# A change to a kernel

A Trainium2 kernel in raw Bass. Each change is traced through the code before it is run; then its result is given, and at the end why.

## The inputs

From the reference program:

~~~python
kernel_name = 'mk_gnn_resnorm_d2_gnn_r8_3890a3'
~~~

The reference program's inputs, by name, type and shape:

~~~text
x: float32 [6250, 64]
src: int32 [200000]
dst: int32 [200000]
edge_attr_16: float32 [200000, 16]
edge_type_8: int32 [200000]
L0_gnn_msg_w: float32 [3, 144, 64]
L0_gnn_msg_b: float32 [3, 64]
L0_gnn_upd_w: float32 [3, 128, 64]
L0_gnn_upd_b: float32 [3, 64]
L1_gnn_bases1: float32 [4, 64, 64]
L1_gnn_coef1: float32 [8, 4]
L1_gnn_wself1: float32 [64, 64]
L1_gnn_bias1: float32 [64]
L1_gnn_bases2: float32 [4, 64, 64]
L1_gnn_coef2: float32 [8, 4]
L1_gnn_wself2: float32 [64, 64]
L1_gnn_bias2: float32 [64]
~~~

## The kernel

This version passes the check below. Parts that the changes do not touch are left out, as marked.

~~~python
import concourse.bass as bass
from concourse import mybir
from contextlib import ExitStack
F32 = mybir.dt.float32
BF16 = mybir.dt.bfloat16
I32 = mybir.dt.int32
ALU = mybir.AluOpType
ACT = mybir.ActivationFunctionType
AX = mybir.AxisListType
P = 128
D = 64
TILES = 8
CHUNK = P * TILES
BUFFERS = 4
GROUP = 7
SPLIT = 4
EPS = 1e-5
def gnn_kernel(nc, xT, x_rows, src, dst, etype, dst_rows, edge_attr,
               msg_w, msg_b, upd_w, upd_b,
               bases1, coef1, wself1, bias1, bases2, coef2, wself2, bias2, out):
    NP = xT.shape[1]
    NW = NP // P
    NG = NW // GROUP
    NCH = edge_attr.shape[0]
    NE = edge_attr.shape[1] // TILES
    LAYERS = msg_w.shape[0]
    RLAYERS = 2
    NB, NR = coef1.shape[1], coef1.shape[0]
    PAIRS = NCH // 2
    QUADS = NCH // BUFFERS
    GN = GROUP * P
    SEG = PAIRS // NG
    assert SEG > 3
    READY_STEPS = 5 + NG
    HALF = [(0, SPLIT), (SPLIT, GROUP)]
    NORM_STEPS = 13
    LATE = 3 + LAYERS + 4 * RLAYERS
    LOADED = 16 * (4 + 3 * LAYERS)
    ds = bass.ds
    with ExitStack() as ctx:
        def sb(name, shape, dt):
            return ctx.enter_context(nc.sbuf_tensor(name, shape, dt))
        def pb(name, shape, dt=F32):
            return ctx.enter_context(nc.psum_tensor(name, shape, dt))
        def sem(name):
            return ctx.enter_context(nc.semaphore(name))
        msg_table = [nc.dram_tensor(f"msg_table{h}", [NP, D], F32).ap() for h in range(2)]
        rel_table = [nc.dram_tensor(f"rel_table{h}", [NP * NR, D], F32).ap() for h in range(2)]
        range_dram = nc.dram_tensor("range_dram", [NCH, 2], I32).ap()
        base_dram = nc.dram_tensor("base_dram", [NCH], F32).ap()
# ... lines 51 to 55 left out
        extreme = sb("extreme", [PAIRS, 2, 2], I32)
        window_range = sb("window_range", [PAIRS, 2, 2], I32)
        window_base = sb("window_base", [PAIRS, 2], F32)
# ... lines 59 to 73 left out
        xaT = sb("xaT", [P, NP], F32)
        a3 = sb("a3", [P, NW, 3 * D], BF16)
        b_rows = sb("b_rows", [P, NW, D], F32)
        agg = sb("agg", [P, NW, D], F32)
        xres = sb("xres", [P, NW, D], F32)
        w_ij_all = sb("w_ij_all", [D, LAYERS, 2 * D], F32)
        w_e_diag = sb("w_e_diag", [TILES * NE, LAYERS, TILES * D], F32)
        b_msg = sb("b_msg", [1, LAYERS, GROUP, D], F32)
        ones = sb("ones", [1, P], F32)
        w_upd_all = sb("w_upd_all", [P, LAYERS, D], F32)
        b_upd_all = sb("b_upd_all", [D, LAYERS], F32)
        w_ij = sb("w_ij", [D, 2 * D], F32)
        w_upd = sb("w_upd", [P, D], F32)
        b_upd = sb("b_upd", [D, 1], F32)
        bases = sb("bases", [D, RLAYERS, NB, D], F32)
# ... lines 89 to 100 left out
        m3 = [sb(f"m3_{q}", [P, TILES, 3 * D], BF16) for q in range(2)]
        part = sb("part", [P, D], F32)
        x_part = sb("x_part", [P, D], F32)
        stage_T = sb("stage_T", [D, GN], F32)
        stage_rows = sb("stage_rows", [P, GROUP, D], F32)
        a_rest = sb("a_rest", [P, GROUP, D], F32)
        rel_buffer = sb("rel_buffer", [P, GROUP, NR * D], F32)
        rel_rows = [rel_buffer[:, k, :] for k in range(GROUP)]
        chunk_dst = rel_buffer[0:PAIRS, :, :].rearrange("p k d -> p (k d)")[:, 0:2 * CHUNK].bitcast(I32) \
# ... lines 110 to 118 left out
        pre = [pb(f"pre{q}", [P, TILES * D]) for q in range(2)]
        sums = [pb(f"sums{q}", [P, TILES * D]) for q in range(2)]
        x_sums = pb("x_sums", [P, TILES * D])
        col_ps = pb("col_ps", [P, P])
        T_ps = [pre[0][:, :], hotT_ps[:, :, :].rearrange("p a b -> p (a b)").bitcast(F32)]
        upd_ps = [sums[1][:, :], x_hotT_ps[:, :, :].rearrange("p a b -> p (a b)").bitcast(F32)]
        rows_ps = x_sums[:, 0:GROUP * D].rearrange("p (w d) -> p w d", d=D)
        a_ps = pre[0][:, 0:GROUP * D].rearrange("p (w d) -> p w d", d=D)
        rel_ps = [T_ps[0], T_ps[1], upd_ps[0]]
        loaded = sem("loaded")
        late_loaded = sem("late_loaded")
# ... lines 130 to 133 left out
        const_pool = sem("const_pool")
        setup_dve = sem("setup_dve")
        def chunk_sems(k):
            names = ["hot_built", "rows_ready", "z_done", "hi_done", "rest_done", "mid_done", "lo_done", "sums_done",
                     "part_done", "agg_added", "hotT_done", "hotT_copied", "pre_done",
                     "xa_rel", "xa_built", "xa_T", "xa_copied", "xb_rel", "xb_built", "xb_sums", "xb_part", "xb_added"]
            s = {n: sem(f"{k}_{n}") for n in names}
            s["attr_loaded"] = [sem(f"{k}_attr_loaded{q}") for q in range(2)]
            for n in ["idx_loaded", "gathered"]:
                s[n] = [sem(f"{k}_{n}{b}") for b in range(BUFFERS)]
            return s
        M = chunk_sems("msg")
        R = chunk_sems("rel")
        agg_zeroed = sem("agg_zeroed")
        xT_staged = sem("xT_staged")
        b_done = sem("b_done")
        ab_done = sem("ab_done")
        b_copied = sem("b_copied")
        a_hi = sem("a_hi")
        a_rested = sem("a_rested")
        a_mid = sem("a_mid")
        a_lo = sem("a_lo")
        x_kept = sem("x_kept")
# ... lines 157 to 181 left out
        def pipeline(eng, rnd, ahead, cycle, end=None, front=None, ranges=True, steps=(), settle=None):
            STEPS = len(steps)
            def at(step, i, k, win):
                step(rnd * NCH + 2 * i + k, rnd * PAIRS + i + k // 2, k % 2, 2 * i + k, win)
# ... lines 186 to 196 left out
            def pair(i):
                whole(i, 1)
                whole(i, 2)
# ... lines 200 to 224 left out
        def flag(eng, of, most):
            return nc.values_load_multi_w_load_instructions(
                of, engines=(eng.engine,), min_val=0, max_val=most,
                skip_runtime_bounds_check_because="the kernel worked it out")[1][0]
        def count_in(eng, name):
            reg = eng.alloc_register(name)
            eng.reg_mov(reg, 0)
            return reg
        def settled(eng, S, visits):
            def settle(n):
                k = eng.snap(visits, min_val=0)
                eng.wait_ge(S["xb_added"], k + 1)
                carry_wait(eng)
                eng.wait_ge(S["agg_added"], n + 3)
                carry_wait(eng)
            return settle
        def carry_wait(eng):
            eng.sem_inc(carried, 1)
        def windows(eng, c, count):
            return nc.values_load_multi_w_load_instructions(
                range_row[0:1, ds(2 * c, 2 * count)], engines=(eng.engine,), min_val=0, max_val=NW - 1,
                skip_runtime_bounds_check_because="the destinations are nodes")[1]
        @block.sync
        def _(sp):
            sp.dma_start(chunk_dst[:, :, :], dst_rows.rearrange("(p a) e -> p a e", a=2)).then_inc(loaded, 16)
            sp.dma_start(dst_sb[:, :], dst).then_inc(loaded, 16)
            sp.dma_start(xaT[0:D, :], xT).then_inc(loaded, 16)
            sp.dma_start(src_sb[:, :], src).then_inc(loaded, 16)
            for l in range(LAYERS):
                sp.dma_start(w_ij_all[:, l, 0:D], msg_w[l, 0:D, :]).then_inc(loaded, 16)
                sp.dma_start(w_ij_all[:, l, D:], msg_w[l, D:2 * D, :]).then_inc(loaded, 16)
            for l in range(LAYERS):
                sp.dma_start(b_msg[:, l, :, :], msg_b[l:l + 1, :].unsqueeze(1).to_broadcast([1, GROUP, D])
                             ).then_inc(loaded, 16)
            sp.wait_ge(const_pool, 1)
            for u in range(TILES):
                sp.dma_start(w_e_diag[u * NE:(u + 1) * NE, :, u * D:(u + 1) * D],
                             msg_w[:, 2 * D:2 * D + NE, :].rearrange("l i o -> i l o")).then_inc(diag_loaded, 16)
            late = [(w_upd_all[:, :, :], upd_w.rearrange("l i o -> i l o")),
                    (rel_sb[:, :], etype),
# ... lines 265 to 282 left out
            def load_indices(S, c, b, rows):
                sp.dma_start(idx[b][:, :], rows[:, ds(c * TILES, TILES)]).then_inc(S["idx_loaded"][b], 16)
            def load_attributes(c, n, q):
                sp.wait_ge(M["pre_done"], n + 1)
                sp.dma_start(attr[q][:, :], edge_attr[ds(c, 1), :, :].rearrange("a f e -> (a f) e")
                             ).then_inc(M["attr_loaded"][q], 16)
            def chunks(S, rnd, rows, following):
                def gathered(i, b):
                    sp.wait_ge(S["gathered"][b], 16 * TILES * (rnd * QUADS + i + 1))
                    sp.sem_inc(S["rows_ready"], 1)
# ... lines 293 to 318 left out
            chunks(R, RLAYERS - 1, rel_sb, None)
            sp.wait_ge(out_stored, 16 * NG)
        @block.gpsimd
        def _(pool):
            pool.memset(w_e_diag[:, :, :], 0.0).then_inc(const_pool, 1)
            pool.iota(col_id[:, :], [[1, P]], base=0, channel_multiplier=0).then_inc(const_pool, 1)
            pool.memset(ones[:, :], 1.0).then_inc(const_pool, 1)
            pool.memset(ident_f[:, :], 0.0).then_inc(const_pool, 1)
            pool.memset(eps_col[:, :], EPS).then_inc(const_pool, 1)
            pool.wait_ge(const_pool, 5)
            pool.affine_select(ident_f[:, :], ident_f[:, :], [[-1, P]], ALU.not_equal, 1.0, base=0,
                               channel_multiplier=1).then_inc(const_pool, 1)
            pool.iota(start_id[:, :], [[P, NW]], base=0, channel_multiplier=0).then_inc(const_pool, 1)
            pool.iota(group_end[:, :], [[GROUP, NG]], base=GROUP, channel_multiplier=0).then_inc(const_pool, 1)
            pool.iota(group_id[:, :], [[1, NG]], base=0, channel_multiplier=0).then_inc(const_pool, 1)
            def gather(S, table, rnd, i, b, used):
                pool.wait_ge(S["idx_loaded"][b], 16 * (rnd * QUADS + i + 1))
                pool.wait_ge(S[used], rnd * NCH + BUFFERS * i + b + 1)
                carry_wait(pool)
                for u in range(TILES):
                    pool.indirect_dma_start(gath[:, b * TILES + u, :], None, table,
                                            bass.IndirectOffsetOnAxis(ap=idx[b][:, u:u + 1], axis=0)
                                            ).then_inc(S["gathered"][b], 16)
            for l in range(LAYERS):
                pool.wait_ge(msg_stored, 16 * NG * (l + 1))
                with pool.Fori(0, QUADS) as i:
                    for b in range(BUFFERS):
                        gather(M, msg_table[l % 2], l, i, b, "z_done")
            for r in range(RLAYERS):
                pool.wait_ge(rel_stored, 16 * NW * (r + 1))
                with pool.Fori(0, QUADS) as i:
                    for b in range(BUFFERS):
                        gather(R, rel_table[r % 2], r, i, b, "rest_done")
        @block.scalar
        def _(act):
            visits = act.alloc_register("act_visits")
            act.reg_mov(visits, 0)
            act.sem_inc(M["hotT_copied"], 1)
            updates, norms, rels = (count_in(act, "act_" + name) for name in ("updates", "norms", "rels"))
            def msg_ahead(n, m, q, c, win):
                w0, w1 = win[0]
                act.wait_ge(M["hotT_done"], n + 1)
                act.activation(hotT[:, :, :], hotT_ps[:, :, :], ACT.Copy).then_inc(M["hotT_copied"], 1)
                with act.If(w0 < w1):
                    with act.Fori(w0, w1):
                        k = act.snap(visits, min_val=0)
                        act.wait_ge(M["xa_T"], k + 2)
                        act.activation(x_hotT[:, :, :], x_hotT_ps[:, :, :], ACT.Copy).then_inc(M["xa_copied"], 1)
                        act.reg_add(visits, visits, 1)
            def msg_front(n, m, q, c, win):
                z = pre[q][:, :].rearrange("p (u d) -> p u d", d=D)
                act.wait_ge(M["z_done"], n + BUFFERS + 1)
                act.wait_ge(M["sums_done"], n + 1)
                act.activation(m3[q][:, :, 0:D], z, ACT.Relu).then_inc(M["hi_done"], 1)
            def msg_cycle(n, m, q, c, win):
                z = pre[q][:, :].rearrange("p (u d) -> p u d", d=D)
                act.wait_ge(M["rest_done"], n + 1)
                act.activation(m3[q][:, :, D:2 * D], z, ACT.Copy).then_inc(M["mid_done"], 1)
            def msg_tables(l, t, j):
                act.wait_ge(b_done, t + 1)
                act.activation(b_rows[:, ds(j * GROUP, GROUP), :], rows_ps, ACT.Copy).then_inc(b_copied, 1)
                act.wait_ge(b_copied, t + 1)
                def store(h):
                    act.dma_start(msg_table[h][ds(j * GN, GN), :].rearrange("(w p) d -> p w d", p=P),
                                  b_rows[:, ds(j * GROUP, GROUP), :]).then_inc(msg_stored, 16)
                if l is None:
                    store(0)
                else:
                    for h in range(2):
                        with act.If(l % 2 < 1 if h == 0 else l % 2 > 0):
                            store(h)
                act.wait_ge(ab_done, t + 2)
                act.activation(a3[:, ds(j * GROUP, GROUP), 0:D], a_ps, ACT.Copy).then_inc(a_hi, 1)
                act.wait_ge(a_rested, t + 1)
                act.activation(a3[:, ds(j * GROUP, GROUP), D:2 * D], a_rest[:, :, :], ACT.Copy).then_inc(a_mid, 1)
            def update(t, j):
                for s, (a, b) in enumerate(HALF):
                    act.wait_ge(aggT_done, 2 * t + s + 1)
                    act.activation(xaT[D:2 * D, ds(j * GN + a * P, (b - a) * P)],
                                   T_ps[s][0:D, 0:(b - a) * P], ACT.Copy).then_inc(aggT_copied, 1)
                for s, (a, b) in enumerate(HALF):
                    act.wait_ge(upd_done, 2 * t + s + 1)
                    act.activation(stage_T[:, a * P:b * P], upd_ps[s][0:D, 0:(b - a) * P],
                                   ACT.Relu, bias=b_upd[:, :]).then_inc(x_updated, 1)
            def root(t):
                act.wait_ge(var_done, t + 1)
                act.activation(rstd[:, :], var[:, :], ACT.Sqrt, bias=eps_col[:, :]).then_inc(std_done, 1)
            act.wait_ge(loaded, LOADED)
            with act.Fori(0, NG) as j:
                act.wait_ge(ab_done, j + 1)
                act.activation(stage_T[:, :], xaT[0:D, ds(j * GN, GN)], ACT.Copy).then_inc(xT_staged, 1)
                msg_tables(None, j, j)
            act.wait_ge(late_loaded, 16 * LATE)
            act.wait_ge(ready_made, READY_STEPS)
            def set_weights(l):
                act.wait_ge(ab_done, (l + 1) * NG + 1)
                act.activation(w_upd[:, :], w_upd_all[:, ds(l, 1), :].rearrange("p a d -> p (a d)"),
                               ACT.Copy).then_inc(weights_set, 1)
                act.activation(b_upd[:, :], b_upd_all[:, ds(l, 1)], ACT.Copy).then_inc(weights_set, 1)
            def update_step(l, j):
                t = act.snap(updates, min_val=0)
                update(t, j)
                msg_tables(l + 1, t + NG, j)
                act.reg_add(updates, updates, 1)
            def norm_step(j):
                t = act.snap(norms, min_val=0)
                update(t + (LAYERS - 1) * NG, j)
                root(t)
                act.reg_add(norms, norms, 1)
            def rel_step(r, j, s):
                t = act.snap(rels, min_val=0)
                if s == 0:
                    for x, (a, b) in enumerate(HALF):
                        act.wait_ge(hT_done, 2 * t + x + 1)
                        act.activation(stage_T[:, a * P:b * P], T_ps[x][0:D, 0:(b - a) * P],
                                       ACT.Copy).then_inc(hT_copied, 1)
                    with act.If(t > 0):
                        act.wait_ge(rel_stored, t * GROUP * 16)
                        carry_wait(act)
                for k in range(*HALF[s]):
                    act.wait_ge(rel_done, t * GROUP + k + 1)
# ... lines 440 to 453 left out
            def rel_ahead(n, m, q, c, win):
                pass
            def rel_cycle(n, m, q, c, win):
                act.wait_ge(R["rows_ready"], n + 1)
                act.wait_ge(R["sums_done"], n + 1)
                act.activation(m3[q][:, :, 0:D], gath[:, ds((c % BUFFERS) * TILES, TILES), :], ACT.Copy).then_inc(R["hi_done"], 1)
                act.wait_ge(R["rest_done"], n + BUFFERS + 1)
                act.activation(m3[q][:, :, D:2 * D], pre[q][:, :].rearrange("p (u d) -> p u d", d=D),
                               ACT.Copy).then_inc(R["mid_done"], 1)
            def last_step(j):
                t = act.snap(norms, min_val=0)
                root(t)
                act.wait_ge(norm, NORM_STEPS * (t + 1))
                act.dma_start(out[ds(j * GN, GN), :].rearrange("(w p) d -> p w d", p=P),
                              xres[:, ds(j * GROUP, GROUP), :]).then_inc(out_stored, 16)
                act.reg_add(norms, norms, 1)
# ... lines 470 to 474 left out
        def _(pe):
# ... lines 476 to 481 left out
            pe.sem_inc(R["sums_done"], 2)
            pe.sem_inc(M["pre_done"], 2)
            pe.sem_inc(M["xa_T"], 1)
            pe.sem_inc(ab_done, 1)
            updates, norms, rels = (count_in(pe, "pe_" + name) for name in ("updates", "norms", "rels"))
            def transposes(to, of):
                for u in range(TILES):
                    last = nc.tensor.transpose(to[:, u, :], of[:, u, :], ident_b[:, :])
                return last
            def expand(to, of, w, stop):
                for u in range(TILES):
                    for k in range(3):
                        last = nc.tensor.matmul(to[:, u * D:(u + 1) * D], of[:, u, :],
                                                a3[:, ds(w, 1), k * D:(k + 1) * D].rearrange("p a d -> p (a d)"),
                                                start=False, stop=stop and k == 2 and u == TILES - 1)
                return last
            def sum_up(to, hots, parts):
                for u in range(TILES):
                    last = nc.tensor.matmul(to[:, 0:3 * D], hots[:, u, :], parts[:, u, :],
                                            start=u == 0, stop=u == TILES - 1)
                return last
            def msg_ahead(l, n, m, q, c, win):
                w0, w1 = win[0]
                pe.wait_ge(M["attr_loaded"][q], 16 * (m + 1))
                pe.wait_ge(M["lo_done"], n + 1)
                nc.tensor.matmul(pre[q][:, :], attr[q][:, :],
                                 w_e_diag[:, ds(l, 1), :].rearrange("p a d -> p (a d)"), start=True, stop=False)
                pe.wait_ge(M["hot_built"], n + 1)
                pe.wait_ge(M["hotT_copied"], n + 1)
                transposes(hotT_ps, hot[q]).then_inc(M["hotT_done"], 1)
                with pe.If(w0 < w1):
                    with pe.Fori(w0, w1) as w:
                        k = pe.snap(visits_a, min_val=0)
                        pe.wait_ge(M["xa_built"], k + 1)
                        transposes(x_hotT_ps, x_hotA).then_inc(M["xa_T"], 1)
                        pe.wait_ge(M["xa_copied"], k + 1)
                        expand(pre[q], x_hotT, w + 1, False)
                        pe.reg_add(visits_a, visits_a, 1)
                pe.wait_ge(M["hotT_copied"], n + 2)
                expand(pre[q], hotT, w0, True).then_inc(M["pre_done"], 1)
# ... lines 522 to 534 left out
            def rel_ahead(n, m, q, c, win):
                pe.wait_ge(R["hot_built"], n + 1)
                carry_wait(pe)
            def msg_tables(t, weights, bias):
                for w in range(GROUP):
                    last = nc.tensor.matmul(x_sums[:, w * D:(w + 1) * D], stage_T[:, w * P:(w + 1) * P],
                                            weights[:, D:2 * D], start=True, stop=True)
                last.then_inc(b_done, 1)
                nc.tensor.matmul(pre[0][:, 0:GROUP * D], ones[:, :], bias, start=True, stop=False)
                for w in range(GROUP):
                    last = nc.tensor.matmul(pre[0][:, w * D:(w + 1) * D], stage_T[:, w * P:(w + 1) * P],
                                            weights[:, 0:D], start=False, stop=w == GROUP - 1)
                last.then_inc(ab_done, 1)
                pe.wait_ge(b_copied, t + 1)
                pe.wait_ge(a_lo, t + 2)
            def transpose_rows(done):
                for s, (a, b) in enumerate(HALF):
                    for w in range(a, b):
                        last = nc.tensor.transpose(T_ps[s][0:D, (w - a) * P:(w - a + 1) * P],
                                                   stage_rows[:, w, :], ident_f[:, :])
                    last.then_inc(done, 1)
            def update(t, j):
                pe.wait_ge(agg_staged, t + 1)
                carry_wait(pe)
                transpose_rows(aggT_done)
                for s, (a, b) in enumerate(HALF):
                    pe.wait_ge(aggT_copied, 2 * t + s + 1)
                    nc.tensor.matmul(upd_ps[s][0:D, 0:(b - a) * P], w_upd[:, :],
                                     xaT[:, ds(j * GN + a * P, (b - a) * P)],
                                     start=True, stop=True).then_inc(upd_done, 1)
                pe.wait_ge(x_updated, 2 * t + 2)
            def update_step(l, j):
                t = pe.snap(updates, min_val=0)
                update(t, j)
                msg_tables(t + NG, w_ij, b_msg[:, ds(l + 1, 1), :, :].rearrange("p a w d -> p (a w d)"))
                pe.wait_ge(x_kept, t + 1)
                carry_wait(pe)
                pe.reg_add(updates, updates, 1)
            def norm_step(j):
                t = pe.snap(norms, min_val=0)
                update(t + (LAYERS - 1) * NG, j)
                carry_wait(pe)
                for w in range(GROUP):
                    last = nc.tensor.transpose(x_sums[:, w * D:(w + 1) * D], stage_T[:, w * P:(w + 1) * P],
                                               ident_f[0:D, 0:D])
                last.then_inc(x3_rows, 1)
                pe.wait_ge(norm, NORM_STEPS * t + 1)
                carry_wait(pe)
                pe.reg_add(norms, norms, 1)
            def rel_step(r, j, s):
# ... lines 585 to 592 left out
                for k in range(a, b):
                    if k >= a + 3:
                        pe.wait_ge(rel_copied, t * GROUP + k - 2)
                        carry_wait(pe)
                    nc.tensor.matmul(rel_ps[k % 3], stage_T[:, k * P:(k + 1) * P],
                                     w_rel[:, ds(r, 1), 0:NR * D].rearrange("p a d -> p (a d)"),
                                     start=True, stop=True).then_inc(rel_done, 1)
                if s == 1:
                    for k in range(GROUP):
                        last = nc.tensor.matmul(x_sums[:, k * D:(k + 1) * D], stage_T[:, k * P:(k + 1) * P],
                                                w_rel[:, ds(r, 1), NR * D:].rearrange("p a d -> p (a d)"),
                                                start=True, stop=True)
                    last.then_inc(self_done, 1)
                pe.wait_ge(rel_copied, t * GROUP + b)
                carry_wait(pe)
                if s == 1:
                    pe.wait_ge(self_added, t + 1)
                    carry_wait(pe)
                    pe.reg_add(rels, rels, 1)
            pe.wait_ge(setup_dve, 1)
            pe.wait_ge(const_pool, 9)
            with pe.Fori(0, NG) as j:
                pe.wait_ge(xT_staged, j + 1)
                msg_tables(j, w_ij_all[:, 0, :], b_msg[:, 0, :, :].rearrange("p w d -> p (w d)"))
            with pe.Fori(0, LAYERS - 1) as l:
                pe.wait_ge(weights_set, 3 * (l + 1))
                carry_wait(pe)
                pe.wait_ge(ready_made, READY_STEPS)
                pe.wait_ge(diag_loaded, 16 * TILES)
# ... lines 622 to 632 left out
        def _(dve):
# ... lines 634 to 642 left out
            dve.sem_inc(M["z_done"], BUFFERS)
            dve.sem_inc(R["rest_done"], BUFFERS)
            dve.sem_inc(a_lo, 1)
            updates, norms, rels = (count_in(dve, "dve_" + name) for name in ("updates", "norms", "rels"))
            dve.wait_ge(const_pool, 9)
            nc.vector.tensor_copy(col_ps[:, :], col_id[:, :])
            nc.vector.tensor_copy(window_start[:, :], start_id[:, :])
            nc.vector.tensor_copy(ident_b[:, :], ident_f[:, :]).then_inc(setup_dve, 1)
            dve.wait_ge(loaded, LOADED)
            nc.vector.tensor_reduce(extreme[:, :, 0], chunk_dst[:, :, :], AX.X, ALU.min).then_inc(range_made, 1)
            nc.vector.tensor_reduce(extreme[:, :, 1], chunk_dst[:, :, :], AX.X, ALU.max).then_inc(range_made, 1)
            dve.wait_ge(range_made, 2)
            nc.vector.tensor_scalar(window_range[:, :, :], extreme[:, :, :], 7, None,
                                    ALU.arith_shift_right).then_inc(range_made, 1)
            dve.wait_ge(range_made, 3)
            nc.vector.tensor_scalar(window_base[:, :], window_range[:, :, 0], float(P), None,
                                    ALU.mult).then_inc(range_made, 1)
            cols = col_ps[:, :].unsqueeze(1).to_broadcast([P, TILES, P])
            def build_first(S, c, n, q):
                dve.wait_ge(S["sums_done"], n + 1)
                nc.vector.tensor_tensor(hot[q][:, :, :], cols,
                                        dst_rel[:, ds(c * TILES, TILES)].unsqueeze(2).to_broadcast([P, TILES, P]),
                                        ALU.is_equal).then_inc(S["hot_built"], 1)
            def build(to, rel, rel_made, done, k, c, w):
                nc.vector.tensor_tensor(rel[:, :], dst_sb[:, ds(c * TILES, TILES)],
                                        window_start[:, ds(w, 1)].to_broadcast([P, TILES]),
                                        ALU.subtract).then_inc(rel_made, 1)
                dve.wait_ge(rel_made, k + 1)
                nc.vector.tensor_tensor(to[:, :, :], cols, rel[:, :].unsqueeze(2).to_broadcast([P, TILES, P]),
                                        ALU.is_equal).then_inc(done, 1)
            def add_extra(S, visits, c, n, q, w0, w1):
                with dve.If(w0 < w1):
                    with dve.Fori(w0, w1) as w:
                        k = dve.snap(visits, min_val=0)
                        dve.wait_ge(S["xb_added"], k + 1)
                        dve.wait_ge(S["agg_added"], n + 2)
                        build(x_hotB, x_relB, S["xb_rel"], S["xb_built"], k, c, w + 1)
                        dve.wait_ge(S["xb_sums"], k + 1)
                        nc.vector.tensor_reduce(x_part[:, :], x_sums[:, 0:3 * D].rearrange("p (k d) -> p d k", d=D),
                                                AX.X, ALU.add).then_inc(S["xb_part"], 1)
                        dve.wait_ge(S["xb_part"], k + 1)
                        to = agg[:, ds(w + 1, 1), :].rearrange("p a d -> p (a d)")
                        nc.vector.tensor_tensor(to, to, x_part[:, :], ALU.add).then_inc(S["xb_added"], 1)
                        dve.reg_add(visits, visits, 1)
            def add_first(S, visits, n, q, w0):
                k = dve.snap(visits, min_val=0)
                dve.wait_ge(S["xb_added"], k + 1)
                dve.wait_ge(S["agg_added"], n + 2)
                dve.wait_ge(S["sums_done"], n + 3)
                nc.vector.tensor_reduce(part[:, :], sums[q][:, 0:3 * D].rearrange("p (k d) -> p d k", d=D),
                                        AX.X, ALU.add).then_inc(S["part_done"], 1)
                dve.wait_ge(S["part_done"], n + 1)
                to = agg[:, ds(w0, 1), :].rearrange("p a d -> p (a d)")
                nc.vector.tensor_tensor(to, to, part[:, :], ALU.add).then_inc(S["agg_added"], 1)
            def msg_ahead(n, m, q, c, win):
                w0, w1 = win[0]
                build_first(M, c, n, q)
                with dve.If(w0 < w1):
                    with dve.Fori(w0, w1) as w:
                        k = dve.snap(visits_a, min_val=0)
                        dve.wait_ge(M["xa_T"], k + 1)
                        build(x_hotA, x_relA, M["xa_rel"], M["xa_built"], k, c, w + 1)
                        dve.reg_add(visits_a, visits_a, 1)
            def msg_front(n, m, q, c, win):
                z = pre[q][:, :].rearrange("p (u d) -> p u d", d=D)
                dve.wait_ge(M["pre_done"], n + 3)
                dve.wait_ge(M["rows_ready"], n + 1)
                nc.vector.tensor_tensor(z, z, gath[:, ds((c % BUFFERS) * TILES, TILES), :], ALU.add).then_inc(M["z_done"], 1)
            def msg_cycle(n, m, q, c, win):
# ... lines 712 to 716 left out
                nc.vector.scalar_tensor_tensor(z, z, 0.0, m3[q][:, :, 0:D], ALU.max,
                                               ALU.subtract).then_inc(M["rest_done"], 1)
                dve.wait_ge(M["mid_done"], n + 1)
                nc.vector.tensor_tensor(m3[q][:, :, 2 * D:], z, m3[q][:, :, D:2 * D],
                                        ALU.subtract).then_inc(M["lo_done"], 1)
                add_extra(M, visits_b, c, n, q, w0, w1)
            def split_tables(t, j):
                to = a3[:, ds(j * GROUP, GROUP), :]
                dve.wait_ge(a_hi, t + 1)
                nc.vector.tensor_tensor(a_rest[:, :, :], a_ps, to[:, :, 0:D], ALU.subtract).then_inc(a_rested, 1)
                dve.wait_ge(a_mid, t + 1)
                nc.vector.tensor_tensor(to[:, :, 2 * D:], a_rest[:, :, :], to[:, :, D:2 * D],
                                        ALU.subtract).then_inc(a_lo, 1)
            def msg_end(n, m, q, c, win):
                add_first(M, visits_b, n, q, win[0][0])
            nc.vector.memset(zeros[:, :, :], 0.0).then_inc(agg_zeroed, 1)
            nc.vector.memset(agg[:, :, :], 0.0).then_inc(agg_zeroed, 1)
            with dve.Fori(0, NG) as j:
                split_tables(j, j)
            dve.wait_ge(range_loaded, 32)
            nc.vector.tensor_tensor(dst_rel[:, :].rearrange("p (c u) -> p c u", u=TILES),
                                    dst_sb[:, :].rearrange("p (c u) -> p c u", u=TILES),
# ... lines 739 to 773 left out
            def stage_agg(j, done):
                nc.vector.tensor_copy(stage_rows[:, :, :], agg[:, ds(j * GROUP, GROUP), :]).then_inc(done, 1)
            def update_step(l, j):
                t = dve.snap(updates, min_val=0)
                stage_agg(j, agg_staged)
                dve.wait_ge(x_updated, 2 * t + 2)
                nc.vector.tensor_copy(xaT[0:D, ds(j * GN, GN)], stage_T[:, :]).then_inc(x_kept, 1)
                nc.vector.tensor_copy(agg[:, ds(j * GROUP, GROUP), :], zeros[:, :, :]).then_inc(agg_zeroed, 1)
                split_tables(t + NG, j)
                dve.reg_add(updates, updates, 1)
            def layer_norm(t, j, more, copy_to):
                at = 0
                bc = [P, GROUP, D]
                x = xres[:, ds(j * GROUP, GROUP), :]
                def step(ins):
                    nonlocal at
                    at += 1
                    ins.then_inc(norm, 1)
                    dve.wait_ge(norm, t * NORM_STEPS + at)
                    carry_wait(dve)
# ... lines 794 to 812 left out
            def norm_step(j):
                t = dve.snap(norms, min_val=0)
                stage_agg(j, agg_staged)
                dve.wait_ge(x3_rows, t + 1)
                carry_wait(dve)
                layer_norm(t, j, rows_ps, stage_rows[:, :, :])
                dve.reg_add(norms, norms, 1)
            def stage_step(j):
                stage_agg(j, h_staged)
# ... lines 822 to 828 left out
            def last_step(j):
                t = dve.snap(norms, min_val=0)
                layer_norm(t, j, agg[:, ds(j * GROUP, GROUP), :], None)
                dve.reg_add(norms, norms, 1)
# ... lines 833 to 840 left out
            def rel_ahead(n, m, q, c, win):
                build_first(R, c, n, q)
# ... lines 843 to 855 left out
            def rel_end(n, m, q, c, win):
                add_first(R, visits_r, n, q, win[0][0])
# ... lines 858 to 871 left out
    def fill(a, length, value):
        to = np.full((length, *a.shape[1:]), value, a.dtype)
        to[:len(a)] = a
        return to
# ... lines 876 to 889 left out
def kernel(**inputs):
# ... lines 891 to 895 left out
    args = [nc.dram_tensor("in_" + k, a.shape, mybir.dt.from_np(a.dtype), kind="ExternalInput").ap()
            for k, a in arrays.items()]
    out = nc.dram_tensor("out", list(arrays["x_rows"].shape), F32, kind="ExternalOutput").ap()
# ... lines 899 to 902 left out
~~~

## The check

Each version is built for the chip and then run in the instruction-level simulator with its race detector on. The run must end, and the outputs must be finite and agree with the reference within bounds. A version can fail by a data race, a semaphore race, a deadlock, NaN or inf, wrong values, a read of memory that it has not written, or a refusal by the build. The simulator fills memory that was never written with NaN and refuses most reads of bytes that still belong to an earlier tile.

## Change 1, to the kernel above

~~~diff
--- before.py
+++ after.py
@@ -35,7 +35,8 @@
     HALF = [(0, SPLIT), (SPLIT, GROUP)]
     NORM_STEPS = 13
     LATE = 3 + LAYERS + 4 * RLAYERS
-    LOADED = 16 * (4 + 3 * LAYERS)
+    LOADED = 16 * 3
+    FIRST_LOADED = 16 * (1 + 3 * LAYERS)
     ds = bass.ds
     with ExitStack() as ctx:
         def sb(name, shape, dt):
@@ -76,13 +77,11 @@
         b_rows = sb("b_rows", [P, NW, D], F32)
         agg = sb("agg", [P, NW, D], F32)
         xres = sb("xres", [P, NW, D], F32)
-        w_ij_all = sb("w_ij_all", [D, LAYERS, 2 * D], F32)
+        w_ij_all = sb("w_ij_all", [D + 1, LAYERS, 2 * D], F32)
         w_e_diag = sb("w_e_diag", [TILES * NE, LAYERS, TILES * D], F32)
-        b_msg = sb("b_msg", [1, LAYERS, GROUP, D], F32)
-        ones = sb("ones", [1, P], F32)
         w_upd_all = sb("w_upd_all", [P, LAYERS, D], F32)
         b_upd_all = sb("b_upd_all", [D, LAYERS], F32)
-        w_ij = sb("w_ij", [D, 2 * D], F32)
+        w_ij = sb("w_ij", [D + 1, 2 * D], F32)
         w_upd = sb("w_upd", [P, D], F32)
         b_upd = sb("b_upd", [D, 1], F32)
         bases = sb("bases", [D, RLAYERS, NB, D], F32)
@@ -101,7 +100,7 @@
         m3 = [sb(f"m3_{q}", [P, TILES, 3 * D], BF16) for q in range(2)]
         part = sb("part", [P, D], F32)
         x_part = sb("x_part", [P, D], F32)
-        stage_T = sb("stage_T", [D, GN], F32)
+        stage_T = sb("stage_T", [D + 1, GN], F32)
         stage_rows = sb("stage_rows", [P, GROUP, D], F32)
         a_rest = sb("a_rest", [P, GROUP, D], F32)
         rel_buffer = sb("rel_buffer", [P, GROUP, NR * D], F32)
@@ -123,7 +122,8 @@
         T_ps = [pre[0][:, :], hotT_ps[:, :, :].rearrange("p a b -> p (a b)").bitcast(F32)]
         upd_ps = [sums[1][:, :], x_hotT_ps[:, :, :].rearrange("p a b -> p (a b)").bitcast(F32)]
         rows_ps = x_sums[:, 0:GROUP * D].rearrange("p (w d) -> p w d", d=D)
-        a_ps = pre[0][:, 0:GROUP * D].rearrange("p (w d) -> p w d", d=D)
+        ab_ps = [(x_sums, pre[0])[s][:, 0:(b - a) * 2 * D].rearrange("p (w d) -> p w d", d=2 * D)
+                 for s, (a, b) in enumerate(HALF)]
         rel_ps = [T_ps[0], T_ps[1], upd_ps[0]]
         loaded = sem("loaded")
         late_loaded = sem("late_loaded")
@@ -145,8 +145,8 @@
         M = chunk_sems("msg")
         R = chunk_sems("rel")
         agg_zeroed = sem("agg_zeroed")
+        first_loaded = sem("first_loaded")
         xT_staged = sem("xT_staged")
-        b_done = sem("b_done")
         ab_done = sem("ab_done")
         b_copied = sem("b_copied")
         a_hi = sem("a_hi")
@@ -246,16 +246,14 @@
                 skip_runtime_bounds_check_because="the destinations are nodes")[1]
         @block.sync
         def _(sp):
+            sp.dma_start(xaT[0:D, :], xT).then_inc(first_loaded, 16)
+            for l in range(LAYERS):
+                sp.dma_start(w_ij_all[0:D, l, 0:D], msg_w[l, 0:D, :]).then_inc(first_loaded, 16)
+                sp.dma_start(w_ij_all[0:D, l, D:], msg_w[l, D:2 * D, :]).then_inc(first_loaded, 16)
+                sp.dma_start(w_ij_all[D:D + 1, l, 0:D], msg_b[l:l + 1, :]).then_inc(first_loaded, 16)
             sp.dma_start(chunk_dst[:, :, :], dst_rows.rearrange("(p a) e -> p a e", a=2)).then_inc(loaded, 16)
             sp.dma_start(dst_sb[:, :], dst).then_inc(loaded, 16)
-            sp.dma_start(xaT[0:D, :], xT).then_inc(loaded, 16)
             sp.dma_start(src_sb[:, :], src).then_inc(loaded, 16)
-            for l in range(LAYERS):
-                sp.dma_start(w_ij_all[:, l, 0:D], msg_w[l, 0:D, :]).then_inc(loaded, 16)
-                sp.dma_start(w_ij_all[:, l, D:], msg_w[l, D:2 * D, :]).then_inc(loaded, 16)
-            for l in range(LAYERS):
-                sp.dma_start(b_msg[:, l, :, :], msg_b[l:l + 1, :].unsqueeze(1).to_broadcast([1, GROUP, D])
-                             ).then_inc(loaded, 16)
             sp.wait_ge(const_pool, 1)
             for u in range(TILES):
                 sp.dma_start(w_e_diag[u * NE:(u + 1) * NE, :, u * D:(u + 1) * D],
@@ -322,10 +320,9 @@
         def _(pool):
             pool.memset(w_e_diag[:, :, :], 0.0).then_inc(const_pool, 1)
             pool.iota(col_id[:, :], [[1, P]], base=0, channel_multiplier=0).then_inc(const_pool, 1)
-            pool.memset(ones[:, :], 1.0).then_inc(const_pool, 1)
             pool.memset(ident_f[:, :], 0.0).then_inc(const_pool, 1)
             pool.memset(eps_col[:, :], EPS).then_inc(const_pool, 1)
-            pool.wait_ge(const_pool, 5)
+            pool.wait_ge(const_pool, 4)
             pool.affine_select(ident_f[:, :], ident_f[:, :], [[-1, P]], ALU.not_equal, 1.0, base=0,
                                channel_multiplier=1).then_inc(const_pool, 1)
             pool.iota(start_id[:, :], [[P, NW]], base=0, channel_multiplier=0).then_inc(const_pool, 1)
@@ -354,6 +351,7 @@
             visits = act.alloc_register("act_visits")
             act.reg_mov(visits, 0)
             act.sem_inc(M["hotT_copied"], 1)
+            act.sem_inc(b_copied, 2)
             updates, norms, rels = (count_in(act, "act_" + name) for name in ("updates", "norms", "rels"))
             def msg_ahead(n, m, q, c, win):
                 w0, w1 = win[0]
@@ -375,21 +373,22 @@
                 act.wait_ge(M["rest_done"], n + 1)
                 act.activation(m3[q][:, :, D:2 * D], z, ACT.Copy).then_inc(M["mid_done"], 1)
             def msg_tables(l, t, j):
-                act.wait_ge(b_done, t + 1)
-                act.activation(b_rows[:, ds(j * GROUP, GROUP), :], rows_ps, ACT.Copy).then_inc(b_copied, 1)
-                act.wait_ge(b_copied, t + 1)
+                w0 = j * GROUP
                 def store(h):
                     act.dma_start(msg_table[h][ds(j * GN, GN), :].rearrange("(w p) d -> p w d", p=P),
                                   b_rows[:, ds(j * GROUP, GROUP), :]).then_inc(msg_stored, 16)
+                for s, (a, b) in enumerate(HALF):
+                    act.wait_ge(ab_done, 2 * t + s + 1)
+                    act.activation(b_rows[:, ds(w0 + a, b - a), :], ab_ps[s][:, :, D:], ACT.Copy).then_inc(b_copied, 1)
+                    act.activation(a3[:, ds(w0 + a, b - a), 0:D], ab_ps[s][:, :, 0:D], ACT.Copy).then_inc(a_hi, 1)
+                act.wait_ge(b_copied, 2 * t + 4)
                 if l is None:
                     store(0)
                 else:
                     for h in range(2):
                         with act.If(l % 2 < 1 if h == 0 else l % 2 > 0):
                             store(h)
-                act.wait_ge(ab_done, t + 2)
-                act.activation(a3[:, ds(j * GROUP, GROUP), 0:D], a_ps, ACT.Copy).then_inc(a_hi, 1)
-                act.wait_ge(a_rested, t + 1)
+                act.wait_ge(a_rested, 2 * t + 4)
                 act.activation(a3[:, ds(j * GROUP, GROUP), D:2 * D], a_rest[:, :, :], ACT.Copy).then_inc(a_mid, 1)
             def update(t, j):
                 for s, (a, b) in enumerate(HALF):
@@ -398,20 +397,18 @@
                                    T_ps[s][0:D, 0:(b - a) * P], ACT.Copy).then_inc(aggT_copied, 1)
                 for s, (a, b) in enumerate(HALF):
                     act.wait_ge(upd_done, 2 * t + s + 1)
-                    act.activation(stage_T[:, a * P:b * P], upd_ps[s][0:D, 0:(b - a) * P],
+                    act.activation(stage_T[0:D, a * P:b * P], upd_ps[s][0:D, 0:(b - a) * P],
                                    ACT.Relu, bias=b_upd[:, :]).then_inc(x_updated, 1)
             def root(t):
                 act.wait_ge(var_done, t + 1)
                 act.activation(rstd[:, :], var[:, :], ACT.Sqrt, bias=eps_col[:, :]).then_inc(std_done, 1)
-            act.wait_ge(loaded, LOADED)
             with act.Fori(0, NG) as j:
-                act.wait_ge(ab_done, j + 1)
-                act.activation(stage_T[:, :], xaT[0:D, ds(j * GN, GN)], ACT.Copy).then_inc(xT_staged, 1)
                 msg_tables(None, j, j)
+            act.wait_ge(first_loaded, FIRST_LOADED)
             act.wait_ge(late_loaded, 16 * LATE)
             act.wait_ge(ready_made, READY_STEPS)
             def set_weights(l):
-                act.wait_ge(ab_done, (l + 1) * NG + 1)
+                act.wait_ge(ab_done, 2 * (l + 1) * NG)
                 act.activation(w_upd[:, :], w_upd_all[:, ds(l, 1), :].rearrange("p a d -> p (a d)"),
                                ACT.Copy).then_inc(weights_set, 1)
                 act.activation(b_upd[:, :], b_upd_all[:, ds(l, 1)], ACT.Copy).then_inc(weights_set, 1)
@@ -430,7 +427,7 @@
                 if s == 0:
                     for x, (a, b) in enumerate(HALF):
                         act.wait_ge(hT_done, 2 * t + x + 1)
-                        act.activation(stage_T[:, a * P:b * P], T_ps[x][0:D, 0:(b - a) * P],
+                        act.activation(stage_T[0:D, a * P:b * P], T_ps[x][0:D, 0:(b - a) * P],
                                        ACT.Copy).then_inc(hT_copied, 1)
                     with act.If(t > 0):
                         act.wait_ge(rel_stored, t * GROUP * 16)
@@ -482,7 +479,6 @@
             pe.sem_inc(R["sums_done"], 2)
             pe.sem_inc(M["pre_done"], 2)
             pe.sem_inc(M["xa_T"], 1)
-            pe.sem_inc(ab_done, 1)
             updates, norms, rels = (count_in(pe, "pe_" + name) for name in ("updates", "norms", "rels"))
             def transposes(to, of):
                 for u in range(TILES):
@@ -535,18 +531,17 @@
             def rel_ahead(n, m, q, c, win):
                 pe.wait_ge(R["hot_built"], n + 1)
                 carry_wait(pe)
-            def msg_tables(t, weights, bias):
-                for w in range(GROUP):
-                    last = nc.tensor.matmul(x_sums[:, w * D:(w + 1) * D], stage_T[:, w * P:(w + 1) * P],
-                                            weights[:, D:2 * D], start=True, stop=True)
-                last.then_inc(b_done, 1)
-                nc.tensor.matmul(pre[0][:, 0:GROUP * D], ones[:, :], bias, start=True, stop=False)
-                for w in range(GROUP):
-                    last = nc.tensor.matmul(pre[0][:, w * D:(w + 1) * D], stage_T[:, w * P:(w + 1) * P],
-                                            weights[:, 0:D], start=False, stop=w == GROUP - 1)
-                last.then_inc(ab_done, 1)
-                pe.wait_ge(b_copied, t + 1)
-                pe.wait_ge(a_lo, t + 2)
+            def msg_tables(t, weights, staged=None):
+                for s, (a, b) in enumerate(HALF):
+                    if staged is not None:
+                        pe.wait_ge(staged, 2 * t + s + 1)
+                    pe.wait_ge(b_copied, 2 * t + s + 1)
+                    pe.wait_ge(a_rested, 2 * t + s + 1)
+                    carry_wait(pe)
+                    for w in range(a, b):
+                        last = nc.tensor.matmul(ab_ps[s][:, w - a, :], stage_T[:, w * P:(w + 1) * P], weights,
+                                                start=True, stop=True)
+                    last.then_inc(ab_done, 1)
             def transpose_rows(done):
                 for s, (a, b) in enumerate(HALF):
                     for w in range(a, b):
@@ -566,7 +561,9 @@
             def update_step(l, j):
                 t = pe.snap(updates, min_val=0)
                 update(t, j)
-                msg_tables(t + NG, w_ij, b_msg[:, ds(l + 1, 1), :, :].rearrange("p a w d -> p (a w d)"))
+                msg_tables(t + NG, w_ij[:, :])
+                pe.wait_ge(b_copied, 2 * (t + NG) + 4)
+                pe.wait_ge(a_lo, t + NG + 2)
                 pe.wait_ge(x_kept, t + 1)
                 carry_wait(pe)
                 pe.reg_add(updates, updates, 1)
@@ -575,7 +572,7 @@
                 update(t + (LAYERS - 1) * NG, j)
                 carry_wait(pe)
                 for w in range(GROUP):
-                    last = nc.tensor.transpose(x_sums[:, w * D:(w + 1) * D], stage_T[:, w * P:(w + 1) * P],
+                    last = nc.tensor.transpose(x_sums[:, w * D:(w + 1) * D], stage_T[0:D, w * P:(w + 1) * P],
                                                ident_f[0:D, 0:D])
                 last.then_inc(x3_rows, 1)
                 pe.wait_ge(norm, NORM_STEPS * t + 1)
@@ -594,12 +591,12 @@
                     if k >= a + 3:
                         pe.wait_ge(rel_copied, t * GROUP + k - 2)
                         carry_wait(pe)
-                    nc.tensor.matmul(rel_ps[k % 3], stage_T[:, k * P:(k + 1) * P],
+                    nc.tensor.matmul(rel_ps[k % 3], stage_T[0:D, k * P:(k + 1) * P],
                                      w_rel[:, ds(r, 1), 0:NR * D].rearrange("p a d -> p (a d)"),
                                      start=True, stop=True).then_inc(rel_done, 1)
                 if s == 1:
                     for k in range(GROUP):
-                        last = nc.tensor.matmul(x_sums[:, k * D:(k + 1) * D], stage_T[:, k * P:(k + 1) * P],
+                        last = nc.tensor.matmul(x_sums[:, k * D:(k + 1) * D], stage_T[0:D, k * P:(k + 1) * P],
                                                 w_rel[:, ds(r, 1), NR * D:].rearrange("p a d -> p (a d)"),
                                                 start=True, stop=True)
                     last.then_inc(self_done, 1)
@@ -610,10 +607,11 @@
                     carry_wait(pe)
                     pe.reg_add(rels, rels, 1)
             pe.wait_ge(setup_dve, 1)
-            pe.wait_ge(const_pool, 9)
+            pe.wait_ge(const_pool, 8)
             with pe.Fori(0, NG) as j:
-                pe.wait_ge(xT_staged, j + 1)
-                msg_tables(j, w_ij_all[:, 0, :], b_msg[:, 0, :, :].rearrange("p w d -> p (w d)"))
+                msg_tables(j, w_ij_all[:, 0, :], staged=xT_staged)
+            pe.wait_ge(b_copied, 2 * NG + 2)
+            pe.wait_ge(a_lo, NG + 1)
             with pe.Fori(0, LAYERS - 1) as l:
                 pe.wait_ge(weights_set, 3 * (l + 1))
                 carry_wait(pe)
@@ -643,20 +641,14 @@
             dve.sem_inc(M["z_done"], BUFFERS)
             dve.sem_inc(R["rest_done"], BUFFERS)
             dve.sem_inc(a_lo, 1)
+            dve.sem_inc(a_rested, 2)
             updates, norms, rels = (count_in(dve, "dve_" + name) for name in ("updates", "norms", "rels"))
-            dve.wait_ge(const_pool, 9)
+            nc.vector.memset(stage_T[D:D + 1, :], 1.0)
+            nc.vector.memset(w_ij_all[D:D + 1, :, D:], 0.0)
+            dve.wait_ge(const_pool, 8)
             nc.vector.tensor_copy(col_ps[:, :], col_id[:, :])
             nc.vector.tensor_copy(window_start[:, :], start_id[:, :])
             nc.vector.tensor_copy(ident_b[:, :], ident_f[:, :]).then_inc(setup_dve, 1)
-            dve.wait_ge(loaded, LOADED)
-            nc.vector.tensor_reduce(extreme[:, :, 0], chunk_dst[:, :, :], AX.X, ALU.min).then_inc(range_made, 1)
-            nc.vector.tensor_reduce(extreme[:, :, 1], chunk_dst[:, :, :], AX.X, ALU.max).then_inc(range_made, 1)
-            dve.wait_ge(range_made, 2)
-            nc.vector.tensor_scalar(window_range[:, :, :], extreme[:, :, :], 7, None,
-                                    ALU.arith_shift_right).then_inc(range_made, 1)
-            dve.wait_ge(range_made, 3)
-            nc.vector.tensor_scalar(window_base[:, :], window_range[:, :, 0], float(P), None,
-                                    ALU.mult).then_inc(range_made, 1)
             cols = col_ps[:, :].unsqueeze(1).to_broadcast([P, TILES, P])
             def build_first(S, c, n, q):
                 dve.wait_ge(S["sums_done"], n + 1)
@@ -720,19 +712,50 @@
                 nc.vector.tensor_tensor(m3[q][:, :, 2 * D:], z, m3[q][:, :, D:2 * D],
                                         ALU.subtract).then_inc(M["lo_done"], 1)
                 add_extra(M, visits_b, c, n, q, w0, w1)
-            def split_tables(t, j):
+            def split_tables(t, j, between=None):
+                dve.wait_ge(a_lo, t + 1)
+                for s, (a, b) in enumerate(HALF):
+                    if between is not None:
+                        between(s)
+                    dve.wait_ge(a_hi, 2 * t + s + 1)
+                    nc.vector.tensor_tensor(a_rest[:, a:b, :], ab_ps[s][:, :, 0:D],
+                                            a3[:, ds(j * GROUP + a, b - a), 0:D],
+                                            ALU.subtract).then_inc(a_rested, 1)
+                dve.wait_ge(a_mid, t + 1)
                 to = a3[:, ds(j * GROUP, GROUP), :]
-                dve.wait_ge(a_hi, t + 1)
-                nc.vector.tensor_tensor(a_rest[:, :, :], a_ps, to[:, :, 0:D], ALU.subtract).then_inc(a_rested, 1)
-                dve.wait_ge(a_mid, t + 1)
                 nc.vector.tensor_tensor(to[:, :, 2 * D:], a_rest[:, :, :], to[:, :, D:2 * D],
                                         ALU.subtract).then_inc(a_lo, 1)
             def msg_end(n, m, q, c, win):
                 add_first(M, visits_b, n, q, win[0][0])
             nc.vector.memset(zeros[:, :, :], 0.0).then_inc(agg_zeroed, 1)
             nc.vector.memset(agg[:, :, :], 0.0).then_inc(agg_zeroed, 1)
-            with dve.Fori(0, NG) as j:
-                split_tables(j, j)
+            def stage_x(j, s):
+                a, b = HALF[s]
+                if isinstance(j, int):
+                    of = xaT[0:D, j * GN + a * P:j * GN + b * P]
+                else:
+                    of = xaT[0:D, ds(j * GN + a * P, (b - a) * P)]
+                nc.vector.tensor_copy(stage_T[0:D, a * P:b * P], of).then_inc(xT_staged, 1)
+            def first_tables(j, more):
+                def stage_next(s):
+                    dve.wait_ge(ab_done, 2 * j + s + 1)
+                    stage_x(j + 1, s)
+                split_tables(j, j, stage_next if more else None)
+            dve.wait_ge(first_loaded, FIRST_LOADED)
+            for s in range(2):
+                stage_x(0, s)
+            dve.wait_ge(loaded, LOADED)
+            nc.vector.tensor_reduce(extreme[:, :, 0], chunk_dst[:, :, :], AX.X, ALU.min).then_inc(range_made, 1)
+            nc.vector.tensor_reduce(extreme[:, :, 1], chunk_dst[:, :, :], AX.X, ALU.max).then_inc(range_made, 1)
+            dve.wait_ge(range_made, 2)
+            nc.vector.tensor_scalar(window_range[:, :, :], extreme[:, :, :], 7, None,
+                                    ALU.arith_shift_right).then_inc(range_made, 1)
+            dve.wait_ge(range_made, 3)
+            nc.vector.tensor_scalar(window_base[:, :], window_range[:, :, 0], float(P), None,
+                                    ALU.mult).then_inc(range_made, 1)
+            with dve.Fori(0, NG - 1) as j:
+                first_tables(j, True)
+            first_tables(NG - 1, False)
             dve.wait_ge(range_loaded, 32)
             nc.vector.tensor_tensor(dst_rel[:, :].rearrange("p (c u) -> p c u", u=TILES),
                                     dst_sb[:, :].rearrange("p (c u) -> p c u", u=TILES),
@@ -777,7 +800,7 @@
                 t = dve.snap(updates, min_val=0)
                 stage_agg(j, agg_staged)
                 dve.wait_ge(x_updated, 2 * t + 2)
-                nc.vector.tensor_copy(xaT[0:D, ds(j * GN, GN)], stage_T[:, :]).then_inc(x_kept, 1)
+                nc.vector.tensor_copy(xaT[0:D, ds(j * GN, GN)], stage_T[0:D, :]).then_inc(x_kept, 1)
                 nc.vector.tensor_copy(agg[:, ds(j * GROUP, GROUP), :], zeros[:, :, :]).then_inc(agg_zeroed, 1)
                 split_tables(t + NG, j)
                 dve.reg_add(updates, updates, 1)
~~~

### Trace

1. Inventory, in diff order.
- `LOADED` falls to 48; `FIRST_LOADED = 16 * (1 + 3 * LAYERS)` is new.
- `w_ij_all`, `w_ij`, `stage_T` grow to 65 partitions; `b_msg`, `ones` go.
- `a_ps` becomes `ab_ps`: half 0 in `x_sums`, half 1 in `pre[0]`.
- `b_done` goes, `first_loaded` comes.
- Sync loads are reordered, the bias going to row 64.
- Pool drops one memset, and its counts fall by one.
- ACT pre-increments `b_copied` by 2, and `msg_tables` works by halves. `stage_T` users are cut to `0:D`. The setup copy of x leaves ACT.
- PE drops the `ab_done` pre-increment and fuses the a and b matmuls.
- DVE pre-increments `a_rested` by 2, memsets row 64, stages x, and splits by halves. The range work moves later.

2. Load counts. `first_loaded` receives one xT load and three loads per layer, which is `16 * (1 + 3 * LAYERS)`. `loaded` receives chunk_dst, dst and src, which is 48. Both waits ask for the full total, so partial DMA increments cannot meet them; the Trainium skill's DMA page says only the full 16 per DMA means landed data, and the total implies that for each.

3. Pool counts. w_e_diag 1, col_id 2, ident_f 3, eps_col 4; `pool.wait_ge(const_pool, 4)` matches. affine_select 5, start_id 6, group_end 7, group_id 8; PE and DVE wait for 8. sync's wait for 1 still means the w_e_diag memset.

4. Who writes the 65th row? `stage_T[D:D+1, :]` is set to 1.0 by DVE. Every later write in the printed code is to `0:D`: stage_x, ACT update, ACT rel_step. `w_ij_all[D, l, 0:D]` comes from msg_b and `w_ij_all[D, :, D:]` from the DVE memset of 0.0. These two write disjoint bytes, columns 0..63 against 64..127 of each layer. Start partition 64 is legal. PE reads them after `pe.wait_ge(staged, 2 * t + s + 1)`. That increment is on a DVE copy placed after both memsets in DVE's strict FIFO and after `first_loaded`. The memsets carry no increment, but `pe.wait_ge(setup_dve, 1)` and the staged wait are both on later DVE instructions, separated by several others. Row 64 of `w_ij` is filled by the third `weights_set` writer, which is left out; whether it copies all rows is not printed. The two printed increments in `set_weights` leave that one for a line the diff does not touch.

5. Arithmetic. Contraction over 65 rows gives x·W + 1·bias in columns 0:D and x·W + 0 in D:2D. That equals the old a table with bias and b table without. Output per window is 128 fp32; four windows make 512, exactly one bank, and three make 384. Each matmul has start=True and nothing accumulates. The flag clears bits, not data, so neighbouring windows survive.

6. Is a PSUM half overwritten before its readers finish? PE at (t, s) waits `b_copied >= 2t+s+1`. With the 2 seeded, that means 2t+s-1 copies, the last being index 2(t-1)+s, which is half s of group t-1. `a_rested >= 2t+s+1` likewise means DVE has read half s of t-1. The a_hi read by ACT is covered, since DVE waited `a_hi >= 2(t-1)+s+1` first. t=0: values 1 and 2 are met by the seeds. t=1: s=0 needs 3, s=1 needs 4, so one and two real copies. Last t=NG-1: s=1 needs 2NG, two groups' seeds and copies up to group NG-2. Every reuse is closed.

7. Bank conflicts between engines. ACT reads half s after `ab_done >= 2t+s+1`; PE's next write is in the other bank. DVE reads half s only after a_hi of half s, by which time ACT has finished both reads of that bank and moves to the other. x_sums and pre[0] are separate full banks. No pair remains.

8. Staging. stage_x(0, s) gives xT_staged 1 and 2. `stage_next(s)` waits `ab_done >= 2j+s+1`, so the matmuls that read columns of half s have ended; then it writes half s of group j+1 and gives 2(j+1)+s+1. PE at t=j+1 waits for just that number. Columns of the other half are disjoint. With j as int in the last trip, `ds(j * GROUP + a, b - a)` takes plain integers; nothing printed makes that illegal.

9. Can the setup loop deadlock? Order for group j: PE(j,0); ACT copies; DVE waits ab_done(j,0), stages, waits a_hi, gives a_rested. PE(j,1) needs only group j-1's second half. DVE then waits ab_done(j,1), a_hi, and a_mid. ACT gives a_mid after `a_rested >= 2t+4`, being 2 seeded plus 2t+2, both already given by DVE. `b_copied >= 2t+4` is ACT's own. `a_lo >= t+1` is seeded by 1 plus t earlier. No cycle. DVE's `loaded` wait depends on DMAs that sync issues before any wait.

10. a_rest reuse. ACT reads all of a_rest for a_mid, and DVE reads it again for `a_lo`; DVE waits `a_mid >= t+1` before finishing group t and `a_lo >= t+2` at the head of group t+1, so group t+1 may write.

11. Leaving setup. PE waits `b_copied >= 2NG+2` (seed 2 plus 2NG) and `a_lo >= NG+1` (seed 1 plus NG): exact. Then pre[0] is free for T_ps[0].

12. Update step, t=0. `update` waits for both aggT_copied before its upd matmuls, so pre[0] has been read. After `x_updated >= 2`, `msg_tables(NG, ...)` waits 2NG+1 and 2NG+2, already met. The closing waits are `b_copied >= 2NG+4` and `a_lo >= NG+2`: exact. DVE uses `a_hi >= 2NG+s+1`, matching setup's 2NG. Middle t=5 shifts all by 10 or 5. The next ACT write to stage_T follows a new upd_done, which PE issues after `x_kept` and after its table matmuls. DVE now also reads x_sums; the next PE write there follows `a_lo`, which follows that read.

13. `set_weights(l)` waits `ab_done >= 2(l+1)NG`. At l=0 that is 2NG, all setup matmuls; at the last l it is every table so far. PE asks for `weights_set` before the next update, and ACT can reach it, so no cycle appears.

14. Norm and relation steps. stage_T reads are cut to `0:D`, matching `ident_f[0:D, 0:D]` and the 64-row w_rel. No row count mismatches. How `pipeline` places steps beside chunks is left out, but the steps occupy the same two banks as before. Space shrinks, since extra partitions cost no bytes per partition and two tensors vanish.

15. Weighing. No fault was found. The riskiest new access is DVE's overwrite of stage_T halves while PE is still multiplying, closed by `dve.wait_ge(ab_done, 2 * j + s + 1)`; next is the reuse of x_sums, closed by the `b_copied` and `a_rested` waits. What remains uncertain is the hidden w_ij copy. The forecast is a pass.

Verdict before the run: it passes the check (chance of passing: 84 in 100).

### Result

The version passed the check.

## Why change 1 passed

A near version failed with a data race:

~~~text
RaceCondition: Serialization hazard (Pool instruction with Q7 core 4 writing SBUF partitions 64-79 then Pool instruction with Q7 core 0 writing SBUF partitions 64-79): the earlier instruction is Pool instruction #7 and engine Pool is only synchronized with Pool instructions through #4 when the current instruction issues; two Q7 cores both reading, or both writing, the same 16 SBUF partitions at the same time can corrupt data and hang the Pool engine (seen on trn2 hardware). Make the Pool engine wait for the earlier instruction's completion before it issues the current one.
Earlier instruction:
[cut]
~~~

From that version to this one:

~~~diff
--- before.py
+++ after.py
@@ -321,9 +321,7 @@
             pool.memset(w_e_diag[:, :, :], 0.0).then_inc(const_pool, 1)
             pool.iota(col_id[:, :], [[1, P]], base=0, channel_multiplier=0).then_inc(const_pool, 1)
-            pool.memset(stage_T[D:D + 1, :], 1.0).then_inc(const_pool, 1)
-            pool.memset(w_ij_all[D:D + 1, :, D:], 0.0).then_inc(const_pool, 1)
             pool.memset(ident_f[:, :], 0.0).then_inc(const_pool, 1)
             pool.memset(eps_col[:, :], EPS).then_inc(const_pool, 1)
-            pool.wait_ge(const_pool, 6)
+            pool.wait_ge(const_pool, 4)
             pool.affine_select(ident_f[:, :], ident_f[:, :], [[-1, P]], ALU.not_equal, 1.0, base=0,
                                channel_multiplier=1).then_inc(const_pool, 1)
@@ -610,5 +608,5 @@
                     pe.reg_add(rels, rels, 1)
             pe.wait_ge(setup_dve, 1)
-            pe.wait_ge(const_pool, 10)
+            pe.wait_ge(const_pool, 8)
             with pe.Fori(0, NG) as j:
                 msg_tables(j, w_ij_all[:, 0, :], staged=xT_staged)
@@ -646,5 +644,7 @@
             dve.sem_inc(a_rested, 2)
             updates, norms, rels = (count_in(dve, "dve_" + name) for name in ("updates", "norms", "rels"))
-            dve.wait_ge(const_pool, 10)
+            nc.vector.memset(stage_T[D:D + 1, :], 1.0)
+            nc.vector.memset(w_ij_all[D:D + 1, :, D:], 0.0)
+            dve.wait_ge(const_pool, 8)
             nc.vector.tensor_copy(col_ps[:, :], col_id[:, :])
             nc.vector.tensor_copy(window_start[:, :], start_id[:, :])
~~~

The easiest place to break is the constant row at partition 64: `stage_T[D:D + 1, :]` must be 1.0 and `w_ij_all[D:D + 1, :, D:]` must be 0.0. Here `nc.vector.memset` writes both, so no Pool instruction in the printed block starts at partition 64. `col_id`, `ident_f`, `eps_col`, `start_id`, `group_end` and `group_id` are all written whole, so a partition keeps the same core.

The near version wrote the two rows with `pool.memset`, right behind the `w_e_diag` memset and the `col_id` iota, with no wait until `pool.wait_ge(const_pool, 6)`. Cores are counted from the operand's start partition. So core 0 serves partitions 64-79 in an instruction that starts at 64, while core 4 serves them in one that starts at 0. The message reports that pair. Its earlier side, #7, is likely the `col_id` iota, and its later side likely the `stage_T` memset; the part of the message that is shown names neither.

The rule on two writing cores comes from the message. The Trainium skill's GPSIMD page supplies the basis: consecutive Pool instructions are not a barrier between Q7 cores.

On Vector, the memsets come before `stage_x` in one strict FIFO, with other Vector operations between. PE waits for `xT_staged` before it reads row 64.

On a chip. No chip run of this version is shown, and a pass in the simulator leaves that open.

The trace in hindsight. The forecast was right. Step 4 decided it: it named DVE as the writer of row 64 and put PE's read behind `staged`. No step asked how Q7 cores map to partitions; step 3 only counted the Pool increments. Step 6 is false in "two groups' seeds": `b_copied` is seeded with 2, one group's worth, and the other 2NG-2 are real copies. Step 12 is false in "waits for both aggT_copied before its upd matmuls": PE waits 2t+1 before the first and 2t+2 before the second. Step 14 is false in "the same two banks": the norm step's `update` also uses `hotT_ps`, `sums[1]` and `x_hotT_ps`, and `rel_ps` takes in `hotT_ps` and `sums[1]`, beside `pre[0]` and `x_sums`. Step 4 left the copy into `w_ij` row 64 open, and steps 13 and 14 leaned on left-out scheduling; the pass settles these in the simulator.

To carry over. When a Pool memset of a few rows at a nonzero start partition is put next to Pool instructions that start at 0, count the Q7 cores from each operand's start and look for a wait between any two that reach the same 16 partitions. Moving such a memset to Vector removes that hazard; its readers are covered if they wait on the increment of that memset or of a later Vector compute instruction.
